# A change to a kernel

A Trainium2 kernel in raw Bass. Each change is traced through the code before it is run; then its result is given, and at the end why.

## The inputs

From the reference program:

~~~python
kernel_name = 'mk_conv_attn_hybrid_d2_conv_nchw512_r4_e19f9f'
~~~

The reference program's inputs, by name, type and shape:

~~~text
x: float32 [16, 128, 16, 16]
L0_conv_Wq: float32 [128, 128, 3, 3]
L0_conv_Wk: float32 [128, 128, 3, 3]
L0_conv_Wv: float32 [128, 128, 3, 3]
L0_conv_Wc: float32 [128, 128, 3, 3]
L0_conv_gamma: float32 [128]
L0_conv_beta: float32 [128]
L1_attn_wq_s: float32 [128, 128]
L1_attn_wk_s: float32 [128, 128]
L1_attn_wv_r: float32 [128, 32]
L1_attn_wq_r: float32 [128, 128]
L1_attn_wk_ret: float32 [16, 16]
L1_attn_w_out: float32 [128, 128]
L1_ffn_Wg: float32 [128, 8]
L1_ffn_W1: float32 [8, 128, 512]
L1_ffn_W2: float32 [8, 512, 128]
~~~

## The kernel

This version passes the check below. Parts that the changes do not touch are left out, as marked.

~~~python
from contextlib import ExitStack
import concourse.bass as bass
from concourse import mybir
F32 = mybir.dt.float32
F32R = mybir.dt.float32r
I32 = mybir.dt.int32
BF16 = mybir.dt.bfloat16
ALU = mybir.AluOpType
ACT = mybir.ActivationFunctionType
AX = mybir.AxisListType
P = 128
NI, HW = 16, 16
PIX = HW * HW
TOK = NI * PIX
PAD = HW + 2
CH = 512
NCH = TOK // CH
G = CH // P
TAPS = [(dy, dx) for dy in range(3) for dx in range(3)]
NEG = -1.0e30
EPS = 1e-5
NE = 8
# ... lines 23 to 25 left out
ROW = P + 4
W_AT, ID_AT = P, P + 1
def f32(ap):
    return ap.bitcast(F32)
def need(eng, semaphore, count):
    if not isinstance(count, int) or count > 0:
        eng.wait_ge(semaphore, count)
# ... lines 33 to 50 left out
        scores = sb("scores", [P, G, P], where=ctx)
# ... lines 52 to 55 left out
        row_max = sb("row_max", [P, G], where=ctx)
# ... lines 57 to 91 left out
        halves = sem("halves")
# ... lines 93 to 113 left out
        ps_m, ps_s, ps_vt, ps_pt, ps_o = bank[0:4], bank[4], bank[5], bank[6], bank[7]
# ... lines 115 to 227 left out
            pool.tensor_copy(consts["rank"][:, :], count8[:, 0, :]).then_inc(const_steps, 1)
            pool.tensor_copy(consts["first_row"][:, :], count8[:, 1, :]).then_inc(const_steps, 1)
# ... lines 230 to 266 left out
            def exponent(c):
                act.wait_ge(shifted, c + 1)
                need(act, probs_ready, c)
                nc.scalar.activation(expd[:, :, :], scores[:, :, :], ACT.Exp, scale=scale).then_inc(a_exp, 1)
# ... lines 271 to 503 left out
            def turn(c):
                pe.wait_ge(probs_ready, c + 1)
                need(pe, probs_t_ready, c)
                for g in range(G):
                    last = pe.transpose(ps_pt[:, g * P:(g + 1) * P], probs[:, g, :], ident[:, :])
                last.then_inc(probs_turned, 1)
# ... lines 510 to 593 left out
def token_attention(nc, ctx, block, sb, sem, bank, pad_h, pad_l, resid, virt, ident, wc_h, wc_l, norm_a, norm_b, power, wq, wk,
                    wvr, wqr_t, ret_blocks, wout, wg, qk_rows, consts, tile_list, out, x_slots, scattered,
                    listed, resid_loaded):
    S, D = 8, 16
    NP = S // 2
    NR = 160
    RV = 34
# ... lines 601 to 626 left out
    o_tok = sb("o_tok", [P, G, P], where=ctx)
    o_t = sb("o_t", [P, CH], where=ctx)
    z2_f = sb("z2_f", [P, CH], where=ctx)
    rows = sb("rows", [P, 2, 2, G, ROW], where=ctx)
    slot_of = sb("slot_of", [P, 2, 2, G], I32, ctx)
    logits = sb("logits", [P, 2, G, NE], where=ctx)
    best = sb("best", [P, 2, G], where=ctx)
    hot = sb("hot", [P, 2, G, NE], where=ctx)
    first = sb("first", [P, G], where=ctx)
    other = sb("other", [P, G, NE], where=ctx)
    chosen = sb("chosen", [P, G, NE], BF16, ctx)
    chunk_count = sb("chunk_count", [P, NE], where=ctx)
    gap = sb("gap", [P, G], where=ctx)
    gap_e = sb("gap_e", [P, G], where=ctx)
    share_sum = sb("share_sum", [P, G], where=ctx)
    spot = sb("spot", [P, G, NE], where=ctx)
    spots = sb("spots", [P, 2, G, NE], where=ctx)
# ... lines 644 to 662 left out
    t_kept = sem("t_kept")
# ... lines 664 to 666 left out
    z_ready = sem("z_ready")
# ... lines 668 to 690 left out
    ret_copied = sem("ret_copied")
    ret_steps = sem("ret_steps")
    gate_exp = sem("gate_exp")
    o_turned = sem("o_turned")
    o_t_ready = sem("o_t_ready")
    out_done = sem("out_done")
    t2_kept = sem("t2_kept")
    z2_turned = sem("z2_turned")
    z2_kept = sem("z2_kept")
    routed = sem("routed")
    logits_kept = sem("logits_kept")
    choice = sem("choice")
    gap_exp = sem("gap_exp")
    counted = sem("counted")
    ranked = sem("ranked")
    spot_read = sem("spot_read")
    rows_ready = sem("rows_ready")
    rows_copied = sem("rows_copied")
    list_steps = sem("list_steps")
    list_sums = sem("list_sums")
# ... lines 711 to 716 stand in the diff
    FIRST, MIDDLE, LAST_BUT_ONE, LAST = range(4)
# ... lines 718 to 725 stand in the diff
        return tensor[:, bass.ds(g * CH, CH)]
    @block.sync
    def _(sp):
        def stack(g, ring):
            def bounce(first, signal):
                sp.dma_start(qk_rows[bass.ds(g, 1), first:first + 2].rearrange("g n c t -> c (g n) t"),
                             f32(qk[:, first:first + 2, :])).then_inc(signal, 16)
            def fill_k(b):
                at = slice(b * PIX, (b + 1) * PIX)
                for slot, n in enumerate((0, 0, 1)):
                    src = qk_rows[bass.ds(g, 1), n, :, at].rearrange("g (p a r) t -> a r (g p) t", p=NP, a=2)
                    for a in range(2):
                        row = 32 * slot + D * a
                        sp.dma_start(f32(k_stack[row:row + D, ring, a:S:2, at]), src[a]).then_inc(stacked[b], 16)
            def fill_q(b):
                at = slice(b * PIX, (b + 1) * PIX)
                for slot, n in enumerate((2, 3, 2)):
                    src = qk_rows[bass.ds(g, 1), n, :, at].rearrange("g (p r) t -> r (g p) t", p=NP)
# ... lines 744 to 762 left out
    def _(pool):
        pool.memset(rvx[:, :, :, 2 * D:RVW], 1.0).then_inc(c_consts, 1)
        pool.memset(rows[:, :, :, :, W_AT:ROW], 0.0).then_inc(c_consts, 1)
        pool.memset(f32(k_stack[:, :, :, :]), 0.0).then_inc(stack_init, 1)
        pool.memset(f32(m_split[:, :, :, :]), 0.0).then_inc(stack_init, 1)
        def rstd(n):
            pool.wait_ge(ln_steps, LS * n + 3)
            pool.tensor_tensor(ln_rstd[:, :], ln_var[:, :], power[:, 0:G], ALU.pow).then_inc(ln_power, 1)
        ones_rows = f32(k_stack[96:100].rearrange("p r s t -> p (r s) t"))
        pool.wait_ge(stack_init, 2)
        pool.memset(ones_rows[0:2, 0:2 * S:2], 1.0).then_inc(ones_made, 1)
        pool.wait_ge(ones_made, 1)
        pool.memset(ones_rows[:, 1:2 * S:2], 1.0).then_inc(ones_made, 1)
        pool.wait_ge(ones_made, 2)
        rstd(0)
        pool.wait_ge(ln_power, 1)
# ... lines 779 to 796 stand in the diff
                        in_=rows[:, ring, k, j, :], in_offset=None).then_inc(scattered[ring], 16)
        rstd(2)
        for g in range(1, NCH):
            rstd(tail_norm(g - 1))
            copy_rows(g - 1, (g - 1) % 2)
            if g + 2 < NCH:
# ... lines 803 to 813 stand in the diff
            nc.scalar.activation(virt[:, n], virt[:, n], ACT.Relu, scale=norm_a[:, n:n + 1],
                                 bias=norm_b[:, n:n + 1]).then_inc(y_done, 1)
        def high(n):
            act.wait_ge(y_done, n + 1)
            nc.scalar.activation(img_h[:, n, 1:1 + HW, 1:1 + HW], virt[:, n], ACT.Copy).then_inc(y_high, 1)
# ... lines 819 to 825 left out
        nc.scalar.activation(wq_h[:, :], wq[:, :], ACT.Copy, scale=float(D) ** -0.5).then_inc(wa_high, 1)
        nc.scalar.activation(wk_h[:, :], wk[:, :], ACT.Copy).then_inc(wa_high, 1)
        for pair in range(2, 6):
            image_pair(pair)
        def keep_t(g, src=ps_x):
            act.wait_ge(t_turned, g + 1)
            nc.scalar.activation(chunk(resid, g), src[:, :], ACT.Copy).then_inc(t_kept, 1)
# ... lines 833 to 845 left out
        def keep_tok(g, half, ring):
            act.wait_ge(tok_done, 2 * g + half + 1)
            need(act, pv_done, 2 * S * (g - 1))
            src = (ps_x, ps_conv)[half][:, 0:2 * NR].rearrange("p (j f) -> p j f", j=2)
            two = slice(2 * half, 2 * half + 2)
            nc.scalar.activation(r_query[:, g, two, :], src[:, :, 0:P], ACT.Copy).then_inc(tok_copied, 1)
            nc.scalar.activation(rvx[:, ring, two, 0:2 * D], src[:, :, P:NR], ACT.Copy).then_inc(tok_copied, 1)
        def place_max(g, b, ring, src=ps_x):
            act.wait_ge(m_turned, 2 * g + b + 1)
            for p in (2, 3):
                nc.scalar.activation(q_stack[96:100, ring, p, b * PIX:(b + 1) * PIX],
                                     src[32 * p:32 * p + 4, 0:PIX], ACT.Copy).then_inc(m_odd, 1)
        def exponent(g, b, s):
            act.wait_ge(st_done, 2 * S * g + S * b + s + 1)
            need(act, pv_done, 2 * S * g + S * b + s - 1)
            nc.scalar.activation(expd[:, s % 2].rearrange("p a i -> p (a i)"), ps_st[s % 2][:, :], ACT.Exp
                                 ).then_inc(exp_done, 1)
        def keep_ret(g, b, half):
            act.wait_ge(pv_done, 2 * S * g + S * b + 4 * half + 4)
            need(act, ret_steps, RS * (2 * g + b - 1))
            nc.scalar.activation(ret[:, b, 4 * half:4 * half + 4].rearrange("p s i f -> p (s i f)"),
                                 ps_pv[half][:, 0:8 * RV], ACT.Copy).then_inc(ret_copied, 1)
# ... lines 868 to 889 stand in the diff
                if stage != LAST:
                    if s == 0:
                        split_k(g + 1)
                    if s == 1:
# ... lines 894 to 906 left out
            for s in range(S):
# ... lines 908 to 912 left out
                if stage != FIRST:
                    if s == 3:
                        keep_z2(g - 1)
                    if s == 5:
                        keep_logits(g - 1, 1 - ring)
                    if s == 4 and g >= 2:
                        share_exp(g - 2)
                if s == 5:
                    keep_ret(g, 1, 0)
                if s == 7 and stage in (FIRST, MIDDLE):
                    split_zt(g + 2)
# ... lines 924 to 929 stand in the diff
        split_k(0)
        split_q(0)
        keep_tok(0, 0, 0)
        keep_tok(0, 1, 0)
        image_pair(6)
# ... lines 935 to 948 stand in the diff
            dve.wait_ge(y_high, n + 1)
            inside = img_l[:, n, 1:1 + HW, 1:1 + HW]
            nc.vector.tensor_tensor(inside, virt[:, n], f32(img_h[:, n, 1:1 + HW, 1:1 + HW]), ALU.subtract
                                    ).then_inc(y_ready, 1)
# ... lines 953 to 955 left out
        nc.vector.scalar_tensor_tensor(wq_l[:, :], wq[:, :], float(D) ** -0.5, f32(wq_h[:, :]), ALU.mult,
                                       ALU.subtract).then_inc(wa_ready, 1)
        dve.wait_ge(wa_high, 2)
        nc.vector.tensor_tensor(wk_l[:, :], wk[:, :], f32(wk_h[:, :]), ALU.subtract).then_inc(wa_ready, 1)
# ... lines 960 to 963 left out
        nc.vector.tensor_scalar(w_tok[:, 0:P], ps_x[:, 0:P], float(D) ** -0.5, None, ALU.mult
                                ).then_inc(w_tok_ready, 1)
        dve.wait_ge(c_consts, 2)
        for n in range(4, 12):
            low(n)
        def add_conv(g, src=ps_conv):
# ... lines 970 to 990 stand in the diff
        def low_zt(g):
            dve.wait_ge(zt_steps, 2 * g + 2)
            nc.vector.tensor_tensor(zt_l[:, :], zt[:, :], f32(zt_h[:, :]), ALU.subtract).then_inc(zt_ready, 1)
        def low_k(g):
            dve.wait_ge(k_high, g + 1)
            nc.vector.tensor_tensor(k_l, ps_conv[:, :], f32(k_h), ALU.subtract).then_inc(k_ready, 1)
        def low_q(g):
            dve.wait_ge(q_high, g + 1)
            nc.vector.tensor_tensor(q_l, ps_x[:, :], f32(q_h), ALU.subtract).then_inc(q_ready, 1)
        def row_max(g, b, s):
            dve.wait_ge(s_done, 2 * S * g + S * b + s + 1)
            nc.vector.tensor_reduce(s_max[:, :, s], ps_s[s % 2][:, :].rearrange("p (a j) -> p a j", a=2), AX.X,
                                    ALU.max).then_inc(max_done, 1)
        def split_max(g, b):
            image = 2 * g + b
            high = m_split[:, :, :, 0:4:2].rearrange("p i q a -> p (i q) a")
            low = m_split[:, :, :, 1:4:2].rearrange("p i q a -> p (i q) a")
            minus = s_neg[:, :, :].rearrange("p i (q a) -> p (i q) a", a=2)
            dve.wait_ge(max_done, S * image + S)
            nc.vector.tensor_scalar(s_neg[:, :, :], s_max[:, :, :], -1.0, None, ALU.mult).then_inc(m_steps, 1)
            dve.wait_ge(m_steps, 3 * image + 1)
            nc.vector.tensor_copy(high, minus).then_inc(m_steps, 1)
            dve.wait_ge(m_steps, 3 * image + 2)
            nc.vector.tensor_tensor(low, minus, f32(high), ALU.subtract).then_inc(m_steps, 1)
        def place_max(g, b, ring, src=ps_x):
            dve.wait_ge(m_turned, 2 * g + b + 1)
            for p in (0, 1):
                nc.vector.tensor_copy(q_stack[96:100, ring, p, b * PIX:(b + 1) * PIX],
                                      src[32 * p:32 * p + 4, 0:PIX]).then_inc(m_even, 1)
        def retrieve(g, b, part):
# ... lines 1021 to 1023 left out
            base = RS * (2 * g + b)
            wide = [P, 2, S, D]
            if part == 0:
# ... lines 1027 to 1032 left out
                dve.wait_ge(ret_steps, base + 3)
                nc.vector.tensor_tensor(sim[:, :, :], sim[:, :, :], r_inv[:, :, :], ALU.mult
                                        ).then_inc(ret_steps, 1)
            if part == 1:
                dve.wait_ge(gate_exp, 2 * g + b + 1)
                nc.vector.tensor_scalar(r_gate[:, :, :], r_gate[:, :, :], 1.0, None, ALU.add
                                        ).then_inc(ret_steps, 1)
                dve.wait_ge(ret_steps, base + 5)
                nc.vector.reciprocal(r_gate[:, :, :], r_gate[:, :, :]).then_inc(ret_steps, 1)
                dve.wait_ge(ret_steps, base + 6)
                nc.vector.tensor_tensor(prod[:, :, :, :], diff, r_gate[:, :, :].unsqueeze(3).broadcast_to(wide),
                                        ALU.mult).then_inc(ret_steps, 1)
            if part == 2:
                dve.wait_ge(ret_steps, base + 7)
                nc.vector.tensor_tensor(prod[:, :, :, :], prod[:, :, :, :], value1, ALU.add
                                        ).then_inc(ret_steps, 1)
                dve.wait_ge(ret_steps, base + 8)
                need(dve, o_turned, g)
# ... lines 1051 to 1118 stand in the diff
                if stage != LAST:
                    if s == 0:
                        low_k(g + 1)
                    if s == 1:
# ... lines 1123 to 1138 left out
            for s in range(S):
# ... lines 1140 to 1152 left out
                if s == 5:
                    retrieve(g, 0, 2)
                if g >= 2 and s == 7:
                    place(g - 2, ring)
            if stage != LAST:
                split_max(g + 1, 0)
            if stage in (FIRST, MIDDLE):
# ... lines 1160 to 1165 stand in the diff
        normalise(0, z_tok, 0)
        add_conv(1, ps_s[0])
        low_zt(0)
        norm_stats(1, t_kept, 1)
# ... lines 1170 to 1177 left out
        low(15)
        for s in range(S):
            row_max(0, 0, s)
            if s == 3:
# ... lines 1182 to 1200 stand in the diff
        dve.wait_ge(list_steps, 1)
        with nc.allow_low_precision(reason="counts of at most eight"):
            nc.vector.tensor_reduce(n_tiles[:, :], past[:, :], AX.X, ALU.add).then_inc(list_steps, 1)
        dve.wait_ge(list_steps, 2)
        nc.vector.tensor_scalar(consts["list_cols"][:, 1:2], n_tiles[:, :], -float(CH), float(CAP), ALU.mult, ALU.add
# ... lines 1206 to 1210 left out
        nc.vector.scalar_tensor_tensor(tile_list[:, :], ps_pv[0][0:2, 0:TILES], consts["list_cap"][:, 0:1],
                                       consts["list_add"][:, :], ALU.min, ALU.add).then_inc(listed, 1)
    @block.tensor
    def _(pe):
        def conv_taps(g, taps, dst=ps_conv):
# ... lines 1216 to 1219 left out
            for t in taps:
                dy, dx = TAPS[t]
                part = (slice(None), bass.ds(2 * g, 2), slice(dy, dy + HW), slice(dx, dx + HW))
                last = split_product(pe, dst[:, :], wc_h[:, t, :], wc_l[:, t, :], img_h[part], img_l[part],
# ... lines 1224 to 1226 left out
        def turn(dst, src, signal):
            for j in range(G):
                last = pe.transpose(dst[:, j * P:(j + 1) * P], src[:, j * P:(j + 1) * P], ident[:, :])
            last.then_inc(signal, 1)
        def flat(t):
            return t[:, :, :].rearrange("p j f -> p (j f)")
        def head_turn(g, dst=ps_x):
# ... lines 1234 to 1245 left out
        def head_tokens(g):
            for half, (ps, free) in enumerate(((ps_x, q_ready), (ps_conv, k_ready))):
                pe.wait_ge(free, g + 1)
                for j in range(2):
                    at = (2 * half + j) * P
                    last = pe.matmul(ps[:, j * NR:(j + 1) * NR], zt[:, at:at + P], w_tok[:, :], start=True,
                                     stop=True)
                last.then_inc(tok_done, 1)
        def scores(g, b, s, ring):
            if s == 0:
                pe.wait_ge(stacked[b], STACK * (g + 1))
            need(pe, max_done, 2 * S * g + S * b + s - 1)
            at = b * PIX
            for i in range(2):
                last = pe.matmul(ps_s[s % 2][:, i * PIX:(i + 1) * PIX],
                                 q_stack[0:96, ring, s // 2, at + i * P:at + (i + 1) * P],
                                 k_stack[0:96, ring, s, at:at + PIX], start=True, stop=True)
            last.then_inc(s_done, 1)
        def turn_max(g, b, dst=ps_x):
            pe.wait_ge(m_steps, 3 * (2 * g + b) + 3)
            for i in range(2):
                src = f32(m_split[:, i].rearrange("p q c -> p (q c)"))
                last = pe.transpose(dst[:, i * P:(i + 1) * P], src, ident[:, :])
            last.then_inc(m_turned, 1)
        def max_placed(image):
            pe.wait_ge(m_even, 2 * image + 2)
            pe.wait_ge(m_odd, 2 * image + 2)
        def shifted_scores(g, b, s, ring):
            need(pe, exp_done, 2 * S * g + S * b + s - 1)
            at = b * PIX
            for i in range(2):
                last = pe.matmul(ps_st[s % 2][:, i * PIX:(i + 1) * PIX],
                                 k_stack[0:100, ring, s, at + i * P:at + (i + 1) * P],
                                 q_stack[0:100, ring, s // 2, at:at + PIX], start=True, stop=True)
            last.then_inc(st_done, 1)
        def retrieve(g, b, s, ring):
            pe.wait_ge(exp_done, 2 * S * g + S * b + s + 1)
            if s % 4 == 0:
                need(pe, ret_copied, 2 * (2 * g + b - 1) + s // 4 + 1)
            if s == 0 and b == 0:
                pe.wait_ge(tok_copied, 4 * g + 4)
            for i in range(2):
                at = ((s % 4) * 2 + i) * RV
                for a in range(2):
# ... lines 1290 to 1324 stand in the diff
            ahead = stage in (FIRST, MIDDLE)
            max_placed(2 * g)
            for s in range(S):
                shifted_scores(g, 0, s, ring)
                scores(g, 1, s, ring)
                if s:
                    retrieve(g, 0, s - 1, ring)
# ... lines 1332 to 1360 left out
            for s in range(S):
# ... lines 1362 to 1373 left out
                if ahead and s == 6:
                    need(pe, logits_kept, g)
                    head_turn_back(g + 2, 2 * g + 3)
                if g >= 2 and s == 6:
                    rank(g - 2)
            retrieve(g, 1, S - 1, ring)
            if stage != LAST:
                need(pe, spot_read, 4 * (g - 2) + 1)
# ... lines 1382 to 1387 stand in the diff
        pe.wait_ge(w_tok_ready, 3)
        head_turn(0)
        conv_taps(1, range(3, 9), ps_s[0])
        head_turn_back(0, 1)
        head_turn(1, ps_s[1])
        conv_taps(2, range(0, 2), ps_pv[0])
# ... lines 1394 to 1401 left out
        conv_taps(2, range(4, 8), ps_pv[0])
        head_k(1)
        for s in range(S):
            scores(0, 0, s, 0)
            if s == 0:
                conv_taps(2, range(8, 9), ps_pv[0])
# ... lines 1408 to 1423 stand in the diff
                  ).then_inc(list_sums, 1)
        pe.wait_ge(list_steps, 4)
        pe.matmul(ps_pv[0][0:2, 0:TILES], consts["list_cols"][:, :], done_by[:, :], start=True, stop=True
                  ).then_inc(list_sums, 1)
    return q_stack, k_stack
def experts(nc, block, sem, bank, pad_h, pad_l, q_stack, k_stack, virt, resid, ident, tile_list, listed, scattered,
            x_slots, w_split, y_slots, out):
    FB = 4
    XR = 8
# ... lines 1433 to 1452 left out
    z_ready = sem("ez_ready")
# ... lines 1454 to 1471 left out
    def _(sp):
        def entry(row, t, top):
            return sp.value_load(tile_list[row:row + 1, t:t + 1], min_val=0, max_val=top)
        def load_rows(t):
            if t >= XR:
                sp.wait_ge(y_placed[t % 2], 16 * G * ((t - XR) // 2 + 1))
            at = entry(1, t, last_row)
            src = x_slots[bass.ds(at, CH)].rearrange("(p j) f -> p (j f)", p=P)
            sp.dma_start(x_rows[:, t % XR].rearrange("p j f -> p (j f)"), src).then_inc(rows_in[t % XR], 16)
        def load_weights(t, first, dst, signal):
            e = entry(0, t, NE - 1)
            src = w_split[bass.ds(e, 1), :, first:first + 2].rearrange("e p n f -> p (e n f)")
# ... lines 1484 to 1595 left out
    def _(pe):
        def turn_z(t):
            pe.wait_ge(rows_in[t % XR], 16 * (t // XR + 1))
            need(pe, z_ready, t)
            for j in range(G):
                last = pe.transpose(pieces(ps_z, j), x_rows[:, t % XR, j, 0:P], ident[:, :])
# ... lines 1602 to 1616 left out
        def turn_y(t):
            pe.wait_ge(y_kept, t + 1)
            need(pe, y_ready, t)
            for j in range(G):
                last = pe.transpose(pieces(ps_t, j), pieces(y_t[:, t % 2], j), ident[:, :])
# ... lines 1622 to 1636 left out
def mixed_kernel(nc, x_chwn, x_cnhw, w_qkv, w_c, gamma, beta, wqs, wks, wvr_d, wqrT, wkretT, wout_d,
                 wg_d, f_w1, f_w2, out, qk_rows, w_split, x_slots, y_slots):
    with ExitStack() as ctx:
        def sb(name, shape, dt=F32, where=ctx):
            return where.enter_context(nc.sbuf_tensor(name, shape, dt))
        def sem(name):
            return ctx.enter_context(nc.semaphore(name))
        bank = [ctx.enter_context(nc.psum_tensor(f"bank{i}", [P, CH], F32)) for i in range(8)]
        resid = sb("resid", [P, TOK])
        wc_h = sb("wc_h", [P, 9, P], F32R)
        wc_l = sb("wc_l", [P, 9, P], F32R)
        ident = sb("ident", [P, P])
# ... lines 1649 to 1660 left out
        ret_blocks = sb("ret_blocks", [P, P])
        wout = sb("wout", [P, P])
        wg = sb("wg", [P, 8])
        consts = {
# ... lines 1665 to 1671 stand in the diff
        tile_list = sb("tile_list", [2, TILES], I32)
        listed = sem("listed")
        resid_loaded = sem("resid_loaded")
        scattered = [sem("scattered0"), sem("scattered1")]
        late_loads = [(gb[:, 0:1], gamma), (gb[:, 1:2], beta), (wq[:, :], wqs), (wk[:, :], wks), (wvr[:, :], wvr_d),
                      (wqr_t[:, :], wqrT), (wout[:, :], wout_d), (wg[:, :], wg_d)]
        with ExitStack() as early:
            stats = sb("stats", [P, NI, NCH // 2, 6], where=early)
            conv_attention(nc, sb, sem, bank, pad_h, pad_l, resid, virt, ident, wc_h, wc_l, x_chwn, x_cnhw,
# ... lines 1681 to 1683 left out
        with ExitStack() as late:
            block = late.enter_context(nc.Block())
            q_stack, k_stack = token_attention(
                nc, late, block, sb, sem, bank, pad_h, pad_l, resid, virt, ident, wc_h, wc_l, norm_a, norm_b, power, wq,
                wk, wvr, wqr_t, ret_blocks, wout, wg, qk_rows, consts, tile_list, out, x_slots, scattered, listed, resid_loaded)
            experts(nc, block, sem, bank, pad_h, pad_l, q_stack, k_stack, virt, resid, ident, tile_list, listed,
# ... lines 1690 to 1692 left out
def kernel(x, L0_conv_Wq, L0_conv_Wk, L0_conv_Wv, L0_conv_Wc, L0_conv_gamma, L0_conv_beta, L1_attn_wq_s,
# ... lines 1694 to 1720 left out
    rows = r.results[0]["out"].reshape(P, NI, PIX // P, P)
    return np.ascontiguousarray(rows.transpose(1, 3, 2, 0).reshape(NI, P, HW, HW))
~~~

## The check

Each version is built for the chip and then run in the instruction-level simulator with its race detector on. The run must end, and the outputs must be finite and agree with the reference within bounds. A version can fail by a data race, a semaphore race, a deadlock, NaN or inf, wrong values, a read of memory that it has not written, or a refusal by the build. The simulator fills memory that was never written with NaN and refuses most reads of bytes that still belong to an earlier tile.

## Change 1, to the kernel above

~~~diff
--- before.py
+++ after.py
@@ -711,6 +711,7 @@
     img_h = pad_h[:, :].rearrange("p (n h w) -> p n h w", n=NI, h=PAD)
     img_l = pad_l[:, :].rearrange("p (n h w) -> p n h w", n=NI, h=PAD)
     ps_conv, ps_s, ps_st, ps_pv, ps_x = bank[0], bank[1:3], bank[3:5], bank[5:7], bank[7]
+    RANK_SPOT = ps_pv[0][:, 3 * P:3 * P + G * NE]
     LATE_TAPS = {4: range(0, 2), 5: range(2, 3), 6: range(3, 4), 7: range(4, 6)}
     STACK = 16 * 9
     RS, LS = 10, 3
@@ -718,8 +719,23 @@
     STEPS = 14
     def stage_of(g):
         return {0: FIRST, NCH - 2: LAST_BUT_ONE, NCH - 1: LAST}.get(g, MIDDLE)
-    def tail_norm(g):
-        return 2 * g + 3 if not isinstance(g, int) or g < NCH - 2 else NCH + g
+    IMAGE_A, IMAGE_B = NCH - 1, NCH
+    def tail_norm(u):
+        return 2 * u + 3 if u < NCH - 2 else NCH + u
+    def chunk_of(u):
+        return min(u, NCH - 1)
+    def tiles_of(u):
+        return {IMAGE_A: slice(0, 2), IMAGE_B: slice(2, G)}.get(u, slice(0, G))
+    def numbers(u):
+        return range(tiles_of(u).start, tiles_of(u).stop)
+    def count_of(u):
+        return len(numbers(u))
+    def columns(u):
+        return slice(tiles_of(u).start * P, tiles_of(u).stop * P)
+    def turn_bank(u):
+        return ps_s[0] if u == IMAGE_A else ps_x
+    def route_bank(u):
+        return ps_s[1] if u == IMAGE_A else ps_conv
     def max_bank(stage):
         return ps_x if stage in (FIRST, MIDDLE) else ps_conv
     def chunk(tensor, g):
@@ -779,18 +795,19 @@
         pool.memset(ones_rows[0:2, 1:2 * S:2], 0.0).then_inc(ones_made, 1)
         pool.wait_ge(ones_made, 3)
         rstd(1)
-        def copy_rows(g, ring):
-            pool.wait_ge(z_ready, tail_norm(g) + 1)
-            pool.tensor_copy(rows[:, ring, 1, :, 0:P], rows[:, ring, 0, :, 0:P]).then_inc(rows_copied, 1)
+        def copy_rows(u, ring):
+            at = tiles_of(u)
+            pool.wait_ge(z_ready, tail_norm(u) + 1)
+            pool.tensor_copy(rows[:, ring, 1, at, 0:P], rows[:, ring, 0, at, 0:P]).then_inc(rows_copied, 1)
             for k in range(2):
-                ids = consts["y_row"][:, k, bass.ds(g * G, G)]
-                pool.tensor_copy(rows[:, ring, k, :, ID_AT:ID_AT + 1].bitcast(I32), ids.unsqueeze(2)
+                ids = consts["y_row"][:, k, chunk_of(u) * G + at.start:chunk_of(u) * G + at.stop]
+                pool.tensor_copy(rows[:, ring, k, at, ID_AT:ID_AT + 1].bitcast(I32), ids.unsqueeze(2)
                                  ).then_inc(rows_copied, 1)
-        def scatter(g, ring, halves=(0, 1)):
-            pool.wait_ge(rows_copied, 3 * g + 3)
-            pool.wait_ge(rows_ready, 2 * g + 2)
-            for k in halves:
-                for j in range(G):
+        def scatter(u, ring):
+            pool.wait_ge(rows_copied, 3 * u + 3)
+            pool.wait_ge(rows_ready, 2 * u + 2)
+            for k in range(2):
+                for j in numbers(u):
                     pool.indirect_dma_start(
                         out=x_slots[:, :],
                         out_offset=bass.IndirectOffsetOnAxis(ap=slot_of[:, ring, k, j:j + 1], axis=0),
@@ -803,11 +820,13 @@
                 rstd(2 * g + 2)
             if g >= 2:
                 scatter(g - 2, g % 2)
-        scatter(NCH - 2, 0, (0,))
-        rstd(tail_norm(NCH - 1))
-        scatter(NCH - 2, 0, (1,))
-        copy_rows(NCH - 1, 1)
-        scatter(NCH - 1, 1)
+        rstd(tail_norm(IMAGE_A))
+        scatter(NCH - 2, 0)
+        rstd(tail_norm(IMAGE_B))
+        copy_rows(IMAGE_A, 1)
+        scatter(IMAGE_A, 1)
+        copy_rows(IMAGE_B, 1)
+        scatter(IMAGE_B, 1)
     @block.scalar
     def _(act):
         def normalise(n):
@@ -868,22 +887,24 @@
         def gate(g, b):
             act.wait_ge(ret_steps, RS * (2 * g + b) + 4)
             nc.scalar.activation(r_gate[:, :, :], sim[:, :, :], ACT.Exp, scale=-1.0).then_inc(gate_exp, 1)
-        def keep_o(g):
-            act.wait_ge(o_turned, g + 1)
-            nc.scalar.activation(o_t[:, :], ps_x[:, :], ACT.Copy).then_inc(o_t_ready, 1)
-        def keep_z2(g):
-            act.wait_ge(z2_turned, g + 1)
-            need(act, routed, g)
-            nc.scalar.activation(z2_f[:, :], ps_conv[:, :], ACT.Copy).then_inc(z2_kept, 1)
-        def keep_logits(g, ring):
-            act.wait_ge(routed, g + 1)
-            need(act, choice, STEPS * (g - 1))
-            nc.scalar.activation(logits[:, ring], ps_conv[:, 0:G * S].rearrange("p (j e) -> p j e", j=G),
+        def keep_o(u):
+            act.wait_ge(o_turned, u + 1)
+            nc.scalar.activation(o_t[:, columns(u)], turn_bank(u)[:, columns(u)], ACT.Copy).then_inc(o_t_ready, 1)
+        def keep_z2(u):
+            act.wait_ge(z2_turned, u + 1)
+            need(act, routed, u)
+            nc.scalar.activation(z2_f[:, columns(u)], route_bank(u)[:, columns(u)], ACT.Copy).then_inc(z2_kept, 1)
+        def keep_logits(u, ring):
+            act.wait_ge(routed, u + 1)
+            need(act, choice, STEPS * (chunk_of(u) - 1))
+            at = tiles_of(u)
+            nc.scalar.activation(logits[:, ring, at],
+                                 route_bank(u)[:, at.start * S:at.stop * S].rearrange("p (j e) -> p j e", e=S),
                                  ACT.Copy).then_inc(logits_kept, 1)
-        def share_exp(g):
-            act.wait_ge(choice, STEPS * g + STEPS)
-            need(act, rows_ready, 2 * g)
-            nc.scalar.activation(gap_e[:, :], gap[:, :], ACT.Exp).then_inc(gap_exp, 1)
+        def share_exp(u):
+            act.wait_ge(choice, STEPS * u + STEPS)
+            need(act, rows_ready, 2 * u)
+            nc.scalar.activation(gap_e[:, tiles_of(u)], gap[:, tiles_of(u)], ACT.Exp).then_inc(gap_exp, 1)
         def body(g, ring, stage):
             for s in range(S):
                 exponent(g, 0, s)
@@ -924,6 +945,32 @@
             keep_ret(g, 1, 1)
             if stage != LAST:
                 place_max(g + 1, 0, 1 - ring)
+        def last_body():
+            g, ring = NCH - 1, 1
+            for s in range(S):
+                exponent(g, 0, s)
+                if s == 2:
+                    gate(g - 1, 1)
+                if s == 4:
+                    keep_o(g - 1)
+                if s == 5:
+                    keep_ret(g, 0, 0)
+                if s == 6:
+                    share_exp(g - 2)
+            keep_ret(g, 0, 1)
+            place_max(g, 1, ring, ps_conv)
+            for s in range(S):
+                exponent(g, 1, s)
+                if s == 2:
+                    gate(g, 0)
+                    keep_z2(g - 1)
+                if s == 4:
+                    keep_logits(g - 1, 0)
+                if s == 5:
+                    keep_ret(g, 1, 0)
+                    keep_o(IMAGE_A)
+            share_exp(g - 1)
+            keep_ret(g, 1, 1)
         keep_t(0)
         split_zt(0)
         keep_t(1, ps_s[1])
@@ -935,14 +982,17 @@
         split_zt(1)
         image_pair(7)
         place_max(0, 0, 0)
-        for g in range(NCH):
+        for g in range(NCH - 1):
             body(g, g % 2, stage_of(g))
+        last_body()
+        keep_z2(IMAGE_A)
         gate(NCH - 1, 1)
-        share_exp(NCH - 2)
-        keep_o(NCH - 1)
-        keep_z2(NCH - 1)
-        keep_logits(NCH - 1, 1)
-        share_exp(NCH - 1)
+        keep_logits(IMAGE_A, 1)
+        keep_o(IMAGE_B)
+        share_exp(IMAGE_A)
+        keep_z2(IMAGE_B)
+        keep_logits(IMAGE_B, 1)
+        share_exp(IMAGE_B)
     @block.vector
     def _(dve):
         def low(n):
@@ -970,21 +1020,22 @@
             dve.wait_ge(conv_done, g + 1)
             need(dve, t_turned, g)
             nc.vector.tensor_tensor(t_chunk[:, :], src[:, :], chunk(resid, g), ALU.add).then_inc(t_ready, 1)
-        def norm_stats(n, kept, g):
-            dve.wait_ge(kept, g + 1)
-            for j in range(G):
+        def norm_stats(n, kept, u):
+            g, at = (u, slice(0, G)) if kept is t_kept else (chunk_of(u), tiles_of(u))
+            dve.wait_ge(kept, u + 1)
+            for j in range(at.start, at.stop):
                 last = nc.vector.bn_stats(ln_stats[:, j, :], chunk(resid, g)[:, j * P:(j + 1) * P])
             last.then_inc(ln_steps, 1)
             dve.wait_ge(ln_steps, LS * n + 1)
             nc.vector.memset(ln_var[:, :], 0.0)
-            for j in range(G):
+            for j in range(at.start, at.stop):
                 last = nc.vector.bn_aggr(ln_mv[:, j, :], ln_stats[:, j, :])
             last.then_inc(ln_steps, 1)
             dve.wait_ge(ln_steps, LS * n + 2)
             nc.vector.tensor_scalar(ln_var[:, :], ln_mv[:, :, 1], EPS, None, ALU.add).then_inc(ln_steps, 1)
-        def normalise(n, dst, g):
+        def normalise(n, dst, g, tiles=range(G)):
             dve.wait_ge(ln_power, n + 1)
-            for j in range(G):
+            for j in tiles:
                 last = nc.vector.tensor_scalar(dst[:, j, :], chunk(resid, g)[:, j * P:(j + 1) * P], ln_mv[:, j, 0:1],
                                                ln_rstd[:, j:j + 1], ALU.subtract, ALU.mult)
             last.then_inc(z_ready, 1)
@@ -1051,68 +1102,70 @@
                 nc.vector.tensor_tensor(o_tok[:, 2 * b:2 * b + 2, :].rearrange("p i (s d) -> p i s d", s=S),
                                         prod[:, :, :, :], r_inv[:, :, :].unsqueeze(3).broadcast_to(wide),
                                         ALU.mult).then_inc(ret_steps, 2)
-        def add_attention(g):
-            dve.wait_ge(out_done, g + 1)
-            nc.vector.tensor_tensor(chunk(resid, g), ps_x[:, :], chunk(resid, g), ALU.add).then_inc(t2_kept, 1)
-        def normalise_t2(g, ring):
-            need(dve, scattered[ring], 2 * G * 16 * (g // 2))
-            normalise(tail_norm(g), rows[:, ring, 0, :, 0:P], g)
-        def route(g, ring, part):
-            base = STEPS * g
-            wide = [P, G, NE]
+        def add_attention(u):
+            dve.wait_ge(out_done, u + 1)
+            kept = chunk(resid, chunk_of(u))[:, columns(u)]
+            nc.vector.tensor_tensor(kept, turn_bank(u)[:, columns(u)], kept, ALU.add).then_inc(t2_kept, 1)
+        def normalise_t2(u, ring):
+            need(dve, scattered[ring], 2 * G * 16 * (chunk_of(u) // 2))
+            normalise(tail_norm(u), rows[:, ring, 0, :, 0:P], chunk_of(u), numbers(u))
+        def route(u, ring, part):
+            base = STEPS * u
+            at = tiles_of(u)
+            wide = [P, count_of(u), NE]
             picked = consts["rank"][:, :].unsqueeze(1).broadcast_to(wide)
             def step(ins, count):
                 ins.then_inc(choice, 1)
                 dve.wait_ge(choice, base + count)
             def mark(n, src, count):
-                step(nc.vector.tensor_tensor(hot[:, n], src, best[:, n, :].unsqueeze(2).broadcast_to(wide),
+                step(nc.vector.tensor_tensor(hot[:, n, at], src, best[:, n, at].unsqueeze(2).broadcast_to(wide),
                                              ALU.is_equal), count)
-                step(nc.vector.tensor_tensor(hot[:, n], hot[:, n], picked, ALU.mult), count + 1)
-                step(nc.vector.tensor_reduce(first[:, :], hot[:, n], AX.X, ALU.max), count + 2)
-                step(nc.vector.tensor_tensor(hot[:, n], hot[:, n], first[:, :].unsqueeze(2).broadcast_to(wide),
-                                             ALU.is_equal), count + 3)
+                step(nc.vector.tensor_tensor(hot[:, n, at], hot[:, n, at], picked, ALU.mult), count + 1)
+                step(nc.vector.tensor_reduce(first[:, at], hot[:, n, at], AX.X, ALU.max), count + 2)
+                step(nc.vector.tensor_tensor(hot[:, n, at], hot[:, n, at],
+                                             first[:, at].unsqueeze(2).broadcast_to(wide), ALU.is_equal), count + 3)
             if part == 0:
-                dve.wait_ge(logits_kept, g + 1)
-                need(dve, gap_exp, g)
-                step(nc.vector.tensor_reduce(best[:, 0, :], logits[:, ring], AX.X, ALU.max), 1)
-                mark(0, logits[:, ring], 2)
+                dve.wait_ge(logits_kept, u + 1)
+                need(dve, gap_exp, u)
+                step(nc.vector.tensor_reduce(best[:, 0, at], logits[:, ring, at], AX.X, ALU.max), 1)
+                mark(0, logits[:, ring, at], 2)
             if part == 1:
-                step(nc.vector.scalar_tensor_tensor(other[:, :, :], hot[:, 0], NEG, logits[:, ring], ALU.mult,
+                step(nc.vector.scalar_tensor_tensor(other[:, at, :], hot[:, 0, at], NEG, logits[:, ring, at], ALU.mult,
                                                     ALU.add), 6)
-                step(nc.vector.tensor_reduce(best[:, 1, :], other[:, :, :], AX.X, ALU.max), 7)
-                mark(1, other[:, :, :], 8)
+                step(nc.vector.tensor_reduce(best[:, 1, at], other[:, at, :], AX.X, ALU.max), 7)
+                mark(1, other[:, at, :], 8)
             if part == 2:
-                need(dve, ranked, g)
-                step(nc.vector.tensor_tensor(chosen[:, :, :], hot[:, 0], hot[:, 1], ALU.add), 12)
-                step(nc.vector.tensor_reduce(chunk_count[:, :], chosen[:, :, :].rearrange("p j e -> p e j"), AX.X,
+                need(dve, ranked, u)
+                step(nc.vector.tensor_tensor(chosen[:, at, :], hot[:, 0, at], hot[:, 1, at], ALU.add), 12)
+                step(nc.vector.tensor_reduce(chunk_count[:, :], chosen[:, at, :].rearrange("p j e -> p e j"), AX.X,
                                              ALU.add), 13)
-                nc.vector.tensor_tensor(consts["counted"][:, bass.ds(g + 1, 1), :].rearrange("p g e -> p (g e)"),
-                                        consts["counted"][:, bass.ds(g, 1), :].rearrange("p g e -> p (g e)"),
+                nc.vector.tensor_tensor(consts["counted"][:, u + 1:u + 2, :].rearrange("p g e -> p (g e)"),
+                                        consts["counted"][:, u:u + 1, :].rearrange("p g e -> p (g e)"),
                                         chunk_count[:, :], ALU.add).then_inc(counted, 1)
-                step(nc.vector.tensor_tensor(gap[:, :], best[:, 1, :], best[:, 0, :], ALU.subtract), 14)
-        def place(g, ring, src=ps_x):
-            dve.wait_ge(ranked, g + 1)
-            wide = [P, 2, G, NE]
-            nc.vector.tensor_tensor(spot[:, :, :], src[:, 0:G * NE].rearrange("p (j e) -> p j e", j=G),
-                                    consts["first_row"][:, :].unsqueeze(1).broadcast_to([P, G, NE]), ALU.add
+                step(nc.vector.tensor_tensor(gap[:, at], best[:, 1, at], best[:, 0, at], ALU.subtract), 14)
+        def place(u, ring, src=ps_x):
+            at, n = tiles_of(u), count_of(u)
+            dve.wait_ge(ranked, u + 1)
+            nc.vector.tensor_tensor(spot[:, at, :], src[:, 0:n * NE].rearrange("p (j e) -> p j e", j=n),
+                                    consts["first_row"][:, :].unsqueeze(1).broadcast_to([P, n, NE]), ALU.add
                                     ).then_inc(spot_read, 1)
-            dve.wait_ge(spot_read, 4 * g + 1)
-            nc.vector.tensor_tensor(spots[:, :, :, :].rearrange("p k j e -> p k (j e)"),
-                                    hot[:, :, :, :].rearrange("p k j e -> p k (j e)"),
-                                    spot[:, :, :].rearrange("p j e -> p (j e)").unsqueeze(1).broadcast_to(
-                                        [P, 2, G * NE]), ALU.mult).then_inc(spot_read, 1)
-            dve.wait_ge(gap_exp, g + 1)
-            need(dve, scattered[ring], 2 * G * 16 * (g // 2))
-            nc.vector.tensor_scalar(share_sum[:, :], gap_e[:, :], 1.0, None, ALU.add).then_inc(spot_read, 1)
-            dve.wait_ge(spot_read, 4 * g + 2)
+            dve.wait_ge(spot_read, 4 * u + 1)
+            nc.vector.tensor_tensor(spots[:, :, at, :].rearrange("p k j e -> p k (j e)"),
+                                    hot[:, :, at, :].rearrange("p k j e -> p k (j e)"),
+                                    spot[:, at, :].rearrange("p j e -> p (j e)").unsqueeze(1).broadcast_to(
+                                        [P, 2, n * NE]), ALU.mult).then_inc(spot_read, 1)
+            dve.wait_ge(gap_exp, u + 1)
+            need(dve, scattered[ring], 2 * G * 16 * (chunk_of(u) // 2))
+            nc.vector.tensor_scalar(share_sum[:, at], gap_e[:, at], 1.0, None, ALU.add).then_inc(spot_read, 1)
+            dve.wait_ge(spot_read, 4 * u + 2)
             with nc.allow_low_precision(reason="row numbers, whole and below 2**24"):
-                nc.vector.tensor_reduce(slot_of[:, ring], spots[:, :, :, :], AX.X, ALU.add
+                nc.vector.tensor_reduce(slot_of[:, ring, :, at], spots[:, :, at, :], AX.X, ALU.add
                                         ).then_inc(rows_ready, 1)
-            dve.wait_ge(spot_read, 4 * g + 3)
-            share = rows[:, ring, :, :, W_AT]
-            nc.vector.reciprocal(share[:, 0], share_sum[:, :]).then_inc(spot_read, 1)
-            dve.wait_ge(spot_read, 4 * g + 4)
-            nc.vector.tensor_tensor(share[:, 1], share[:, 0], gap_e[:, :], ALU.mult).then_inc(rows_ready, 1)
+            dve.wait_ge(spot_read, 4 * u + 3)
+            share = rows[:, ring, :, at, W_AT]
+            nc.vector.reciprocal(share[:, 0], share_sum[:, at]).then_inc(spot_read, 1)
+            dve.wait_ge(spot_read, 4 * u + 4)
+            nc.vector.tensor_tensor(share[:, 1], share[:, 0], gap_e[:, at], ALU.mult).then_inc(rows_ready, 1)
         def body(g, ring, stage):
             for s in range(S):
                 row_max(g, 1, s)
@@ -1160,6 +1213,30 @@
                 low_zt(g + 2)
             if stage != LAST:
                 place_max(g + 1, 0, 1 - ring)
+        def last_body():
+            g, ring = NCH - 1, 1
+            for s in range(S):
+                row_max(g, 1, s)
+                if s in (1, 2, 3):
+                    retrieve(g - 1, 1, s - 1)
+                if s == 5:
+                    add_attention(g - 1)
+                if s == 6:
+                    norm_stats(tail_norm(g - 1), t2_kept, g - 1)
+                if s in (2, 3, 4):
+                    route(g - 2, ring, s - 2)
+            split_max(g, 1)
+            place_max(g, 1, ring, ps_conv)
+            normalise_t2(g - 1, 0)
+            place(g - 2, ring, RANK_SPOT)
+            for part in range(3):
+                retrieve(g, 0, part)
+            for part in range(3):
+                route(g - 1, 0, part)
+            add_attention(IMAGE_A)
+            norm_stats(tail_norm(IMAGE_A), t2_kept, IMAGE_A)
+            place(g - 1, 0)
+            normalise_t2(IMAGE_A, 1)
         dve.wait_ge(resid_loaded, 16)
         add_conv(0)
         norm_stats(0, t_kept, 0)
@@ -1182,19 +1259,21 @@
                 add_conv(2, ps_pv[0])
         split_max(0, 0)
         place_max(0, 0, 0)
-        for g in range(NCH):
+        for g in range(NCH - 1):
             body(g, g % 2, stage_of(g))
-        for part in range(3):
-            route(NCH - 2, 0, part)
+        last_body()
         for part in range(3):
             retrieve(NCH - 1, 1, part)
-        place(NCH - 2, 0, ps_s[0])
-        add_attention(NCH - 1)
-        norm_stats(tail_norm(NCH - 1), t2_kept, NCH - 1)
-        normalise_t2(NCH - 1, 1)
+        route(IMAGE_A, 1, 0)
+        route(IMAGE_A, 1, 1)
+        add_attention(IMAGE_B)
+        norm_stats(tail_norm(IMAGE_B), t2_kept, IMAGE_B)
+        route(IMAGE_A, 1, 2)
+        place(IMAGE_A, 1, ps_s[0])
+        normalise_t2(IMAGE_B, 1)
         for part in range(3):
-            route(NCH - 1, 1, part)
-        place(NCH - 1, 1, ps_s[1])
+            route(IMAGE_B, 1, part)
+        place(IMAGE_B, 1, ps_s[1])
         dve.wait_ge(list_sums, 1)
         nc.vector.tensor_scalar(past[:, :], consts["steps_of"][:, :], ps_st[0][0:NE, 0:1], None, ALU.is_lt
                                 ).then_inc(list_steps, 1)
@@ -1290,35 +1369,40 @@
                     last = pe.matmul(ps_pv[s // 4][:, at:at + RVW], expd[:, s % 2, a, i * P:(i + 1) * P],
                                      rvx[:, ring, 2 * b + a, :], start=(a == 0), stop=(a == 1))
             last.then_inc(pv_done, 1)
-        def tail_turn(g):
-            pe.wait_ge(ret_steps, RS * (2 * g + 2))
-            turn(ps_x, flat(o_tok), o_turned)
-        def tail_out(g):
-            pe.wait_ge(o_t_ready, g + 1)
-            for j in range(G):
-                last = pe.matmul(ps_x[:, j * P:(j + 1) * P], o_t[:, j * P:(j + 1) * P], wout[:, :], start=True, stop=True)
+        def tail_turn(u):
+            pe.wait_ge(ret_steps, RS * (u + chunk_of(u) + 1 if u >= IMAGE_A else 2 * u + 2))
+            for j in numbers(u):
+                last = pe.transpose(turn_bank(u)[:, j * P:(j + 1) * P], o_tok[:, j, :], ident[:, :])
+            last.then_inc(o_turned, 1)
+        def tail_out(u):
+            pe.wait_ge(o_t_ready, u + 1)
+            for j in numbers(u):
+                last = pe.matmul(turn_bank(u)[:, j * P:(j + 1) * P], o_t[:, j * P:(j + 1) * P], wout[:, :], start=True,
+                                 stop=True)
             last.then_inc(out_done, 1)
-        def tail_turn_back(g, ring):
-            pe.wait_ge(z_ready, tail_norm(g) + 1)
-            for j in range(G):
-                last = pe.transpose(ps_conv[:, j * P:(j + 1) * P], rows[:, ring, 0, j, 0:P], ident[:, :])
+        def tail_turn_back(u, ring):
+            pe.wait_ge(z_ready, tail_norm(u) + 1)
+            for j in numbers(u):
+                last = pe.transpose(route_bank(u)[:, j * P:(j + 1) * P], rows[:, ring, 0, j, 0:P], ident[:, :])
             last.then_inc(z2_turned, 1)
-        def rank(g, dst=ps_x):
-            pe.wait_ge(choice, STEPS * g + 12)
-            need(pe, counted, g)
-            wide = G * NE
-            pe.matmul(dst[:, 0:wide], consts["before"][:, :], chosen[:, :, :].rearrange("p j e -> p (j e)"),
+        def rank(u, dst=ps_x):
+            at, n = tiles_of(u), count_of(u)
+            pe.wait_ge(choice, STEPS * u + 12)
+            need(pe, counted, u)
+            wide = n * NE
+            pe.matmul(dst[:, 0:wide], consts["before"][:, :], chosen[:, at, :].rearrange("p j e -> p (j e)"),
                       start=True, stop=False)
-            for j in range(G - 1):
+            for j in range(n - 1):
                 pe.matmul(dst[:, (j + 1) * NE:wide].rearrange("p (j e) -> p j e", e=NE), consts["all_ones"][:, :],
-                          chosen[:, j:j + 1, :].broadcast_to([P, G - 1 - j, NE]), start=False, stop=False)
+                          chosen[:, at.start + j:at.start + j + 1, :].broadcast_to([P, n - 1 - j, NE]), start=False,
+                          stop=False)
             pe.matmul(dst[:, 0:wide].rearrange("p (j e) -> p j e", e=NE), consts["all_ones"][:, :],
-                      consts["counted"][:, g:g + 1, :].broadcast_to([P, G, NE]), start=False, stop=True
+                      consts["counted"][:, u:u + 1, :].broadcast_to([P, n, NE]), start=False, stop=True
                       ).then_inc(ranked, 1)
-        def tail_route(g):
-            pe.wait_ge(z2_kept, g + 1)
-            for j in range(G):
-                last = pe.matmul(ps_conv[:, j * S:(j + 1) * S], z2_f[:, j * P:(j + 1) * P], wg[:, :], start=True,
+        def tail_route(u):
+            pe.wait_ge(z2_kept, u + 1)
+            for j in numbers(u):
+                last = pe.matmul(route_bank(u)[:, j * S:(j + 1) * S], z2_f[:, j * P:(j + 1) * P], wg[:, :], start=True,
                                  stop=True)
             last.then_inc(routed, 1)
         def body(g, ring, stage=MIDDLE):
@@ -1382,6 +1466,39 @@
                 turn_max(g + 1, 0)
             if ahead:
                 head_k(g + 2)
+        def last_body():
+            g, ring = NCH - 1, 1
+            max_placed(2 * g)
+            for s in range(S):
+                shifted_scores(g, 0, s, ring)
+                scores(g, 1, s, ring)
+                if s:
+                    retrieve(g, 0, s - 1, ring)
+                if s == 4:
+                    tail_turn(g - 1)
+                if s == 5:
+                    tail_out(g - 1)
+                if s == 6:
+                    rank(g - 2, RANK_SPOT)
+            retrieve(g, 0, S - 1, ring)
+            pe.wait_ge(logits_kept, g - 1)
+            turn_max(g, 1, ps_conv)
+            max_placed(2 * g + 1)
+            for s in range(S):
+                shifted_scores(g, 1, s, ring)
+                if s:
+                    retrieve(g, 1, s - 1, ring)
+                if s == 2:
+                    tail_turn_back(g - 1, 0)
+                if s == 3:
+                    tail_route(g - 1)
+                if s == 5:
+                    tail_turn(IMAGE_A)
+                if s == 6:
+                    tail_out(IMAGE_A)
+                if s == 7:
+                    rank(g - 1)
+            retrieve(g, 1, S - 1, ring)
         pe.matmul(ps_x[:, 0:P], wqr_t[:, :], ret_blocks[:, :], start=True, stop=True).then_inc(folded, 1)
         conv_taps(0, range(9))
         conv_taps(1, range(0, 3), ps_s[0])
@@ -1408,16 +1525,19 @@
         turn_max(0, 0)
         pe.wait_ge(ones_made, 3)
         pe.wait_ge(t_ready, 3)
-        for g in range(NCH):
+        for g in range(NCH - 1):
             body(g, g % 2, stage_of(g))
-        rank(NCH - 2, ps_s[0])
-        tail_turn(NCH - 1)
-        tail_out(NCH - 1)
-        tail_turn_back(NCH - 1, 1)
-        tail_route(NCH - 1)
-        rank(NCH - 1, ps_s[1])
-        pe.wait_ge(counted, NCH)
-        pe.matmul(ps_st[0][0:NE, 0:2], consts["counted"][:, NCH, :], consts["all_ones"][:, 0:2], start=True, stop=True
+        last_body()
+        tail_turn_back(IMAGE_A, 1)
+        tail_route(IMAGE_A)
+        tail_turn(IMAGE_B)
+        tail_out(IMAGE_B)
+        rank(IMAGE_A, ps_s[0])
+        tail_turn_back(IMAGE_B, 1)
+        tail_route(IMAGE_B)
+        rank(IMAGE_B, ps_s[1])
+        pe.wait_ge(counted, NCH + 1)
+        pe.matmul(ps_st[0][0:NE, 0:2], consts["counted"][:, NCH + 1, :], consts["all_ones"][:, 0:2], start=True, stop=True
                   ).then_inc(list_sums, 1)
         pe.wait_ge(list_steps, 2)
         pe.matmul(ps_st[1][0:NE, 0:1], consts["upto"][:, :], n_tiles[:, :], start=True, stop=True
@@ -1665,7 +1785,7 @@
             "rank": sb("rank", [P, NE]), "first_row": sb("first_row", [P, NE]), "steps_of": sb("steps_of", [NE, NE]),
             "tile_no": sb("tile_no_f", [NE, TILES]), "y_row": sb("y_row", [P, 2, NCH * G], I32),
             "before": sb("before", [P, P], BF16), "upto": sb("upto", [NE, NE], BF16),
-            "all_ones": sb("all_ones", [P, P], BF16), "counted": sb("counted_so_far", [P, NCH + 1, NE], BF16),
+            "all_ones": sb("all_ones", [P, P], BF16), "counted": sb("counted_so_far", [P, NCH + 2, NE], BF16),
             "list_cols": sb("list_cols", [NE, 2], BF16), "list_add": sb("list_add", [2, TILES]),
             "list_cap": sb("list_cap", [2, 1]),
         }
~~~

### Trace

1. Hunks in order.
 - Names: `RANK_SPOT` = `ps_pv[0][:, 384:416]` (bank 5). Units `IMAGE_A` = 7 and `IMAGE_B` = 8 split chunk 7 into tiles 0:2 and 2:4, with `turn_bank`, `route_bank` and `columns`.
 - Pool: `copy_rows`/`scatter` take units; tail is rstd(15), scatter(6), rstd(16), then copy and scatter for 7 and 8.
 - ACT: `keep_o`, `keep_z2`, `keep_logits`, `share_exp` by unit; new `last_body` and epilogue.
 - DVE: `norm_stats`, `normalise`, `add_attention`, `route`, `place` by unit; new `last_body` and epilogue.
 - PE: `tail_*` and `rank` by unit; new `last_body`, with rank(5) moved to `RANK_SPOT`; final sum reads `counted[9]`.
 - SBUF: `counted` grows from 9 to 10 entries of 16 bytes.

2. Norm numbers. `tail_norm` gives 13 for unit 5, then 14, 15, 16 for 6, 7, 8. Pool's loop runs rstd 3..14 interleaved, then 15 and 16. DVE issues norm_stats(14), then 15, then 16, so `ln_steps` reaches 45, 48, 51 and `z_ready` reaches 15, 16, 17. Partial `bn_aggr` leaves two old tiles in `ln_mv`, finite and written by norm 14; `normalise` reads only `numbers(u)`. Nothing unwritten is read.

3. `counted` index. route(8) writes entry 9 and the final matmul reads entry `NCH + 1` = 9 after `pe.wait_ge(counted, NCH + 1)`. Ten entries hold 0..9, so the bound is met. rank(7) and rank(8) use n = 2: one `all_ones` matmul over columns 8:16, taken from `at.start + 0`. The shapes [P,1,8] agree.

4. Scatter totals. Ring 1 gets scatters 1, 3, 5 of 128 each, making 384; units 7 and 8 add 4 DMAs × 16 = 64 each, ending at 512 as before. Can the wait for 384 in place(8) be met by the wrong increments? scatter(7) is issued only after `rows_ready` 16, from place(7), and DVE had already waited for 384 in place(7). The first 384 are therefore complete before any further one starts.

5. `rows` and `slot_of`, ring 1. place(8) writes tiles 2:4 while scatter(7) may read tiles 0:2. The bytes are disjoint. For k = 0, `normalise_t2(8, 1)` writes tiles 2 and 3 only. No shared byte.

6. Deadlock, last body. DVE goes place(5), retrieve(7,0), route(6), add_attention(7), norm_stats(15), place(6), normalise_t2(7).
 - place(5) needs `ranked` 6 (PE first half, s=6) and `gap_exp` 6 (ACT first half, s=6).
 - retrieve(7,0,1) needs `gate_exp` 15, given by ACT second half, s=2.
 - route(6) needs `logits_kept` 7 from ACT s=4, after PE's tail_route(6) at s=3.
 - PE tail_turn(7) waits `RS * (7 + 7 + 1)` = 150, exactly image 14. ACT keep_o(7) sits after exponent 5, which PE has already fed.
 - place(6) needs rank(6) (PE s=7) and share_exp(6), which needs `choice` 98 and `rows_ready` 12.
 All have earlier producers.

7. Deadlock, epilogue. ACT keep_z2(7) needs `z2_turned` 8, PE's next item, whose `z_ready` 16 needs rstd(15). Pool reaches rstd(15) after scatter(5), which needs only place(5). gate(7,1) needs `ret_steps` 154 from retrieve(7,1,0). tail_turn(8) waits 160. route(7,2) needs `ranked` 7. share_exp(7) needs `choice` 112 and `rows_ready` 14. rstd(16) follows scatter(6) and needs norm_stats(16). No cycle is found.

8. Banks of unit 7. tail_turn(7) writes `ps_s[0]` after `max_placed(15)`, so every row_max read has ended. `ps_s[1]` likewise. rank(7) reuses `ps_s[0]` after `choice` 110, later on DVE than add_attention(7). rank(8) uses `ps_s[1]` after keep_logits(7). tail_turn(8) uses `ps_x` after `ret_steps` 160, later on DVE than place(6). These are ordered.

9. Does anything else use bank 5 when rank(5) writes `RANK_SPOT`? Retrieval fills columns 0 to 7·34 + 96 = 334, so bytes 384:416 are free, and a later `start=True` clears bits, not data. Values survive. The accesses share a bank and all quadrants, however. The Trainium skill's PSUM page states that two engines on the same bank and quadrant at once raise a collision even at disjoint columns, and that the guard must be by bank.

10. PE against ACT. ACT at first-half s=5 runs exponent(7,0,5), then `keep_ret(g, 0, 0)`, reading `ps_pv[half][:, 0:8 * RV]` in bank 5. PE at s=6 runs shifted_scores (exponents through 4), retrieve(7,0,5) (exponent 5), then `rank(g - 2, RANK_SPOT)`. rank waits `choice` 82 and `counted` 5, both from DVE's route work. Could that work imply keep_ret(7,0,0)? route(5) follows retrieve(6,1,·), which depends on gate(6,1) at ACT s=2, earlier than keep_ret. The previous `ret_copied` wait, at PE's retrieve(7,0,4), is 2·13 + 1 + 1 = 28, the previous image's copies; keep_ret(7,0,0) makes 29. Nothing orders rank(5)'s write with that read, and both become ready just after exponent 5.

11. PE against DVE. place(5) reads `RANK_SPOT` on DVE after place_max(7,1) and normalise_t2(6,0). PE's second half opens on `max_placed(15)`, given by place_max, before that read. retrieve(7,1,0) at s=1 writes bank 5 after `ret_copied` 29 only; no `spot_read` wait stands before it. tail_turn_back(6) at s=2 waits `z_ready` 15, which also precedes place(5). The old path held the rank bank with `need(pe, spot_read, 4 * (g - 2) + 1)` before reuse; `last_body` has no such wait. This is a second unordered same-bank pair, over retrieve(7,1,0..3).

12. Does printed code elsewhere rely on disjoint columns? Place_max splits ACT and DVE by quadrant (partitions 64 up against 0 to 36), retrieval waits for `ret_copied` per bank, and the last ranks take separate banks. The printed code keeps engines apart by bank or quadrant, so this hunk is the exception.

13. Weighing. Counts, indices, slots and the wait graph close; values would be right by bytes. What remains is bank 5: rank(5) against keep_ret(7,0,0), met first, then place(5) against retrieve(7,1,·). The forecast is a data race in the form of a PSUM bank conflict. The doubt is whether the detector compares banks or only bytes.

Verdict before the run: it fails with a data race (chance of passing: 35 in 100).

### Result

The version failed with a data race.

~~~text
PsumBankConflict: PSUM bank conflict (core 0): PE WRITE(bank5) and the earlier Activation READ(bank5) both use PSUM bank 5, partitions 0-31, and nothing orders them: the earlier instruction is Activation instruction #381 and engine PE is only synchronized with Activation instructions through #380.
Prior Instruction I-2976 : ACT Activation wait:S[ret_steps]>=130 out=[dt.float32@ret_set:[[1088, 128], [1, 272]]] in=[dt.float32@bank5_set:[[512, 128], [1, 272]], 0, 1, 0] func=ActivationFunctionType.Copy  update:S[ret_copied]++1
Current Instruction I-6665 :  PE Matmult wait:S[counted]>=5 out=[dt.float32@bank5_set+384:[[512, 128], [1, 32]]] in=[dt.bfloat16@chosen_set:[[32, 128], [1, 32]], dt.bfloat16@before_set:[[128, 128], [1, 128]]] start_tensor_calc=True stop_tensor_calc=False tile_size=(128, 128) tile_position=(0, 0) 
~~~

## Trying a fix

Step 10 found it: I-6665, waiting `counted` 5 and writing `bank5_set+384`, is rank(5). I-2976, waiting `ret_steps` 130, is `keep_ret(g, 0, 0)`, #381. The repair must also end step 11's pair. Moving rank(5) to `ps_x` after `add_attention(g - 1)` frees bank 5 from both.

~~~diff
--- before.py
+++ after.py
@@ -712,5 +712,4 @@
     img_l = pad_l[:, :].rearrange("p (n h w) -> p n h w", n=NI, h=PAD)
     ps_conv, ps_s, ps_st, ps_pv, ps_x = bank[0], bank[1:3], bank[3:5], bank[5:7], bank[7]
-    RANK_SPOT = ps_pv[0][:, 3 * P:3 * P + G * NE]
     LATE_TAPS = {4: range(0, 2), 5: range(2, 3), 6: range(3, 4), 7: range(4, 6)}
     STACK = 16 * 9
@@ -1229,5 +1228,5 @@
             place_max(g, 1, ring, ps_conv)
             normalise_t2(g - 1, 0)
-            place(g - 2, ring, RANK_SPOT)
+            place(g - 2, ring)
             for part in range(3):
                 retrieve(g, 0, part)
@@ -1480,5 +1479,6 @@
                     tail_out(g - 1)
                 if s == 6:
-                    rank(g - 2, RANK_SPOT)
+                    pe.wait_ge(t2_kept, g)
+                    rank(g - 2)
             retrieve(g, 0, S - 1, ring)
             pe.wait_ge(logits_kept, g - 1)
~~~

`t2_kept` 7 puts rank(5) after DVE's last read of unit 6 in `ps_x`; ACT's `keep_o` ended before `tail_out`. rank(6) waits `choice` 96, which follows place(5). The new wait closes no cycle, since `add_attention(6)` needs only `out_done` 7, issued at s = 5, and the next increment needs `out_done` 8. The risk left is a conflict among the unit 7 and 8 banks that the first fault hid. Chance of passing: 86 in 100.

The patched version passed the check.

The run confirms that with rank(5) in `ps_x` and PE waiting for `t2_kept`, no conflict is left in the simulator; the patched version was not run on a chip. It does not show step 11's pair alone. The patch cures the fault. It gives up the spare columns of bank 5 and makes PE wait for `add_attention(6)` at `s == 6`, before rank(5) and all that follows it. "needs only `out_done` 7" holds for the wait inside `add_attention(6)` but leaves out its place in the queue: `row_max(7,1,5)` and `retrieve(6,1,2)` stand before it on DVE. Both have earlier producers.

## Why change 1 failed

The deciding rule, in the message and in the Trainium skill's PSUM page, is that the guard goes by bank and quadrant, so disjoint columns give no protection.

Before the change, the body wrote its ranks to `ps_x`, outside the `ps_pv` banks. The wait `need(pe, spot_read, 4 * (g - 2) + 1)` stood under `if stage != LAST:`.

A chip would be harmed when the accesses overlap: the page reports error 1004 and wrong data for the colliding reader, here `ret`.

The trace in hindsight. The forecast was right. Step 10 decided it, and its numbers recount correctly.

Step 11 is false in "over retrieve(7,1,0..3)": the range is 0..2. `gate(7,0)` waits for `ret_steps` 144, which DVE issues after `place(5)`. `keep_z2(6)` follows that gate on ACT, and PE's `tail_route(6)` waits for it before `retrieve(7,1,3)`. Its remark that the old path held the rank bank with the `spot_read` wait is true only of the stages before the last; the old last stage did not run that wait either.

That narrower second pair, which no run showed, is absent from the patched version, where `place` reads `ps_x`.

Two smaller slips changed nothing. Step 2 says that the old tiles in `ln_mv` were written by norm 14; that holds for norm 15, but at norm 16 the old tiles 0:2 were written by norm 15. Step 9 calls 384:416 bytes; they are float32 columns.

The result settles the doubt in step 13: the detector compares banks and partitions, not only bytes.

To carry over. When a matmul result is moved into spare columns of a PSUM bank, list every other engine's access to that bank and quadrant, and find a wait that orders each one, even where the columns are disjoint.
